# A change to a kernel

A Trainium2 kernel in raw Bass. Each change is traced through the code before it is run; then its result is given, and at the end why.

## The inputs

From the reference program:

~~~python
kernel_name = 'mk_seq_preln_d1_jaxref_r8_8492e7'
~~~

The reference program's inputs, by name, type and shape:

~~~text
L0_attn_x: float32 [2, 1024, 128]
L0_attn_h_filter: float32 [4, 128]
L0_attn_g_filter: float32 [4, 128]
L0_attn_h_synth: float32 [4, 128]
L0_attn_g_synth: float32 [4, 128]
L0_attn_norm_gamma: float32 [128]
L0_attn_norm_beta: float32 [128]
L0_ffn_gate_w: float32 [16, 128]
L0_ffn_up_w: float32 [16, 512, 128]
L0_ffn_up_b: float32 [16, 512]
L0_ffn_gw: float32 [16, 512, 128]
L0_ffn_gb: float32 [16, 512]
L0_ffn_down_w: float32 [16, 128, 512]
L0_ffn_down_b: float32 [16, 128]
L0_ffn_sh_gate_w: float32 [256, 128]
L0_ffn_sh_up_w: float32 [256, 128]
L0_ffn_sh_down_w: float32 [128, 256]
~~~

## The kernel

This version passes the check below. Parts that the changes do not touch are left out, as marked.

~~~python
from contextlib import ExitStack
import concourse.bass as bass
from concourse import mybir
ALU = mybir.AluOpType
ACT = mybir.ActivationFunctionType
AX = mybir.AxisListType
F32 = mybir.dt.float32
F16 = mybir.dt.float16
BF16 = mybir.dt.bfloat16
I32 = mybir.dt.int32
U32 = mybir.dt.uint32
U16 = mybir.dt.uint16
P = 128
LN_EPS = 1e-5
ATTN_EPS = 1e-6
HEAD = 8
def wavelet_attention_moe(nc, x, packed, weights, shared, down_b, out):
    NB, SEQ, C = x.shape
    TOK = NB * SEQ
    E, _, KINDS, FT, _ = weights.shape
    SHT = shared.shape[1] // KINDS
    CAP = -(-TOK * 2 // E)
    BLK = TOK // 256
    BPB = BLK // NB
    NT = TOK // P
    N1, N2 = SEQ // 2, SEQ // 4
    ROW = C + E
    GBUF = 6
    CH = CAP // P
    BITS = 30
    LOW = 14
    HI = 16
    h_rows = nc.dram_tensor("h_rows", [TOK, ROW], F32)
    ctx = ExitStack()
    with ctx:
        ctx.enter_context(nc.allow_low_precision(reason="exact integers"))
        def sb(name, shape, dt=F32):
            return ctx.enter_context(nc.sbuf_tensor(name, shape, dt))
        def sem(name):
            return ctx.enter_context(nc.semaphore(name))
        bank = [ctx.enter_context(nc.psum_tensor(f"bank{i}", [P, 512], F32)) for i in range(8)]
# ... lines 42 to 44 left out
        earlier = sb("earlier", [P, P], BF16)
# ... lines 46 to 50 left out
        taps = consts[:, 0:16]
# ... lines 52 to 59 left out
        diag = sb("diag", [P, 14, P])
# ... lines 61 to 71 left out
        at = [0]
        def carve(n, base=None):
            if base is not None:
                at[0] = base
            a = area[:, at[0]:at[0] + n]
            at[0] += n
            return a
        xn_tok = carve(2048, 0).rearrange("p (i c) -> p i c", i=NT)
        xp = carve(4 * 514).rearrange("p (r b n) -> p r b n", r=2, b=NB)
        l1p = carve(2 * 516).rearrange("p (b n) -> p b n", b=NB)
        h1p = carve(2 * 514).rearrange("p (b n) -> p b n", b=NB)
        r1p = carve(2 * 514).rearrange("p (b n) -> p b n", b=NB)
        h2p = carve(2 * 258).rearrange("p (b n) -> p b n", b=NB)
        ap_ = carve(2 * 258).rearrange("p (b n) -> p b n", b=NB)
        one_hi = carve(2048, 0).bitcast(F16).rearrange("p (n a e) -> p n a e", a=HI, e=8)
# ... lines 87 to 107 left out
        SGB = 1024 // CAP
        sgate_e = sgate[:, :, :].rearrange("p t n -> p (t n)").rearrange("p (s n) -> p s n", n=CAP)
        UP_BANKS = [bank[i] for i in (0, 1, 2, 6, 7)]
        def up_bank(q):
            return UP_BANKS[q % len(UP_BANKS)]
        stats = sb("stats", [P, NT, 6])
        mean_var = sb("mean_var", [P, NT, 2])
# ... lines 115 to 129 left out
        s_wT = [sem(f"s_wT{e}") for e in range(E)]
        s_shw = sem("s_shw")
        s_ident = sem("s_ident")
        s_pool = sem("s_pool")
        s_masks = sem("s_masks")
        s_diag = sem("s_diag")
        s_comb = sem("s_comb")
        s_rstd = sem("s_rstd")
        s_const = sem("s_const")
        s_shift = sem("s_shift")
        s_pad = sem("s_pad")
        s_xnv = sem("s_xnv")
        s_xna = sem("s_xna")
        s_h1 = sem("s_h1")
        s_h1a = sem("s_h1a")
        s_h2 = sem("s_h2")
        s_vT = sem("s_vT")
        s_kT = sem("s_kT")
        s_attn = sem("s_attn")
        s_attnT = sem("s_attnT")
        s_apv = sem("s_apv")
        s_apa = sem("s_apa")
        s_up2h = sem("s_up2h")
        s_up2 = sem("s_up2")
        s_r1v = sem("s_r1v")
        s_r1a = sem("s_r1a")
        s_stats = sem("s_stats")
        s_aff = sem("s_aff")
        s_x1b = sem("s_x1b")
        s_centre = sem("s_centre")
        s_gcp = sem("s_gcp")
# ... lines 161 to 165 left out
        s_xnT = sem("s_xnT")
        s_xp = sem("s_xp")
        s_l1 = sem("s_l1")
        s_l2 = sem("s_l2")
# ... lines 170 to 216 left out
        s_dve = sem("s_dve")
# ... lines 218 to 222 left out
        PHASE = ((1, 0), (0, 1), (1, 1), (0, 2))
        TAPS = (((0, 0), (1, 1), (2, 2)), ((3, 1), (4, 2)))
        def tap_sum(f, k):
            return (taps[:, 8 + 4 * f:9 + 4 * f], comb[:, f, 2:3], taps[:, 11 + 4 * f:12 + 4 * f],
                    comb[:, f, 0:1], comb[:, f, 1:2])[k]
        NORMS = [("x", 0), ("x", 1), ("t", 0), ("t", 1), ("x1", 0), ("t", 2), ("x1", 1), ("t", 3), ("x1", 2), ("x1", 3)]
        def norm_no(kind, g):
            return NORMS.index((kind, g)) + 1
        def norm_tiles_of(n):
            kind, g = NORMS[n - 1]
            return tiles(g) if kind == "x" else group(g)
        LAST = NT // 4 - 1
        def group(g):
            return slice(4 * g, 4 * g + 4)
        def psum_t(i):
            return bank[i // 4][:, (i % 4) * P:(i % 4 + 1) * P]
        def tiles(b):
            return slice(b * NT // NB, (b + 1) * NT // NB)
        ROUNDS = [b for b in range(BITS - LOW - 2, -1, -2)] + [b for b in range(LOW - 2, -1, -2)]
        PERIOD = 5
        ROUNDS_HIGH = (BITS - LOW) // 2
        def keys_of(r):
            return key[:, 0 if r < ROUNDS_HIGH else 2, :]
        block = ctx.enter_context(nc.Block())
        @block.sync
        def _(sp):
            def load_x(b):
                sp.dma_start(x_tok[:, tiles(b), :].rearrange("p (k r) c -> p k (r c)", r=2),
                             x_v[:, b * BPB:(b + 1) * BPB, :]).then_inc(s_x[b], 16)
            load_x(0)
            sp.dma_start(consts[:, :], packed).then_inc(s_const, 16)
            load_x(1)
            sp.dma_start(sh_wT[:, :, :], shared).then_inc(s_shw, 16)
            for e in range(E):
                sp.dma_start(wT[:, e, :, :, :], weights[e]).then_inc(s_wT[e], 16)
            for b in range(NB):
# ... lines 259 to 272 left out
        def _(pool):
            step = [0]
            def link(ins):
                step[0] += 1
                ins.then_inc(s_pool, 1)
                pool.wait_ge(s_pool, step[0])
# ... lines 279 to 281 left out
            pool.memset(half_pow[:, :], -0.5)
            pool.memset(xp[:, :, :, 0:1], 0.0)
            pool.memset(xp[:, :, :, N1 + 1:N1 + 2], 0.0)
            pool.memset(l1p[:, :, 0:1], 0.0)
            pool.memset(l1p[:, :, N1 + 1:N1 + 4], 0.0)
            pool.memset(vT[:, :, C:C + 1], 1.0)
            for band, n in ((h1p, N1), (r1p, N1), (h2p, N2), (ap_, N2)):
                pool.memset(band[:, :, 0:1], 0.0)
                last = pool.memset(band[:, :, n + 1:n + 2], 0.0)
            last.then_inc(s_pad, 1)
            link(pool.memset(same8[:, :], 1.0))
# ... lines 293 to 296 left out
            pool.tensor_copy(same8_bf[:, :], same8[:, :])
            pool.tensor_scalar(neg_half8[:, :], same8[:, :], -0.5, 0.0, ALU.mult, ALU.add)
            pool.memset(cnt[:, 4:6], 0.0)
            pool.memset(cnt[:, 6:7], float(P))
# ... lines 301 to 307 left out
            pool.iota(token_no[:, :], pattern=[[1, 2], [256, BLK], [0, E]], base=0, channel_multiplier=2,
                      allow_small_or_imprecise_dtypes=True).then_inc(s_masks, 1)
            def norm_scale(n):
                w = norm_tiles_of(n)
                pool.wait_ge(s_stats, n)
                pool.tensor_tensor(rstd[:, w], var_eps[:, w], half_pow[:, w], ALU.pow).then_inc(s_rstd, 1)
            for n in range(1, len(NORMS) + 1):
                norm_scale(n)
            def shared_add(n):
                pool.wait_ge(s_shdn, n + 1)
                x1_n = x1[:, group(n), :].rearrange("p i c -> p (i c)")
                pool.tensor_tensor(x1_n, sh_down[:, :], x1_n, ALU.add).then_inc(s_base, 1)
            for n in range(LAST + 1):
                for t in range(SHT):
                    pool.wait_ge(s_shsil, SHT * n + t + 1)
                    pool.wait_ge(s_shupe, SHT * n + t + 1)
                    if n >= 2:
                        pool.wait_ge(s_shout, n - 1)
                    pool.tensor_tensor(sh_hid[:, n % 2, t, :], sh_up[:, t, :], sgate[:, t, :], ALU.mult).then_inc(s_shhid, 1)
                if n:
                    shared_add(n - 1)
            def gather(e):
                g, k = divmod(e, 8)
                if e % 8 == 0:
                    pool.wait_ge(s_rows, g + 1)
                if e >= GBUF:
                    pool.wait_ge(s_eo, CH * (e - GBUF + 1))
                for c in range(CH):
                    pool.indirect_dma_start(out=gath[:, e % GBUF, c, :], out_offset=None, in_=h_rows[:, :],
                                            in_offset=bass.IndirectOffsetOnAxis(ap=rows[:, g, c, k:k + 1], axis=0),
                                            ).then_inc(s_gath[e % GBUF], 16)
            def scatter(e):
                g, k = divmod(e, 8)
                if e == 0:
                    pool.wait_ge(s_store, 16 * (NT // 4))
                else:
                    pool.wait_ge(s_scat, 16 * CH * e)
                for c in range(CH):
                    pool.wait_ge(s_eo, CH * e + c + 1)
                    pool.indirect_dma_start(out=out_rows, in_=eo[:, e % 2, c, :], in_offset=None,
                                            out_offset=bass.IndirectOffsetOnAxis(ap=rows[:, g, c, k:k + 1], axis=0),
                                            compute_op=ALU.add).then_inc(s_scat, 16)
# ... lines 350 to 358 left out
        def weigh(act, e):
            act.wait_ge(s_eb, e + 1)
            for c in range(CH):
                act.activation(eo[:, e % 2, c, :], eo[:, e % 2, c, :], ACT.Copy,
                               scale=gath[:, e % GBUF, c, C + e:C + e + 1]).then_inc(s_eo, 1)
        @block.scalar
        def _(act):
            def diagonals(first, scales):
                for k, scale in enumerate(scales):
                    last = act.activation(diag[:, first + k, :], ident[:, :], ACT.Copy, scale=scale)
                last.then_inc(s_diag, 1)
            def norm_tiles(those, dst, src):
                for i in those:
                    last = act.activation(dst(i), src(i), ACT.Identity, bias=shift[:, i:i + 1],
                                          scale=rstd[:, i:i + 1])
                return last
            def norm_x(b):
                act.wait_ge(s_shift, b + 1)
                norm_tiles(range(8 * b + 1, 8 * b + 8, 2), lambda i: xn_tok[:, i, :],
                           lambda i: x_tok[:, i, :]).then_inc(s_xna, 1)
            def keep_xp(b, r):
                act.wait_ge(s_xnT, 2 * b + r + 1)
                act.copy(xp[:, r, b, 1:N1 + 1], bank[2 * b + r][:, :]).then_inc(s_xp, 1)
            act.wait_ge(s_ident, 1)
            act.wait_ge(s_const, 16)
            diagonals(0, [taps[:, 4 + k:5 + k] for k in range(4)])
            act.wait_ge(s_gcp, 1)
            act.copy(gate_cT[:, :], bank[6][:, 0:E]).then_inc(s_gc, 1)
            norm_x(0)
            act.wait_ge(s_pad, 1)
            keep_xp(0, 0)
            keep_xp(0, 1)
            norm_x(1)
            keep_xp(1, 0)
            keep_xp(1, 1)
            act.wait_ge(s_comb, 1)
            diagonals(9, [tap_sum(1, k) for k in range(5)])
            diagonals(4, [tap_sum(0, k) for k in range(5)])
            for b in range(NB):
                act.wait_ge(s_h1, b + 1)
                act.copy(h1p[:, b, 1:N1 + 1], bank[4 + b][:, :]).then_inc(s_h1a, 1)
            act.wait_ge(s_l2, 1)
            act.activation(expf[:, :], l2f[:, :], ACT.Exp).then_inc(s_exp, 1)
            act.wait_ge(s_qvT, 1)
            act.copy(vT[:, :, 0:C], bank[6][:, :].rearrange("p (k c) -> p k c", k=4)).then_inc(s_vT, 1)
            act.wait_ge(s_qvT, 2)
            act.copy(kT[:, :], bank[7][:, :]).then_inc(s_kT, 1)
            act.wait_ge(s_attnT, 2)
            act.copy(ap_[:, 1, 1:N2 + 1], bank[7][:, 0:N2]).then_inc(s_apa, 1)
            for b in range(NB):
                act.wait_ge(s_up2, b + 1)
                act.copy(r1p[:, b, 2:N1 + 2:2], bank[5 + b][:, 0:N2]).then_inc(s_r1a, 1)
            def normalise_sum(g):
                act.wait_ge(s_shift, norm_no("t", g))
                norm_tiles(range(4 * g, 4 * g + 4), lambda i: x1[:, i, :], psum_t).then_inc(s_aff, 1)
            def features(g):
                act.wait_ge(s_shift, norm_no("x1", g))
                norm_tiles(range(4 * g, 4 * g + 4), lambda i: hrow[:, i, 0:C],
                           lambda i: x1[:, i, :]).then_inc(s_hna, 1)
            def keep_x1T(g):
                act.wait_ge(s_x1Tp, g + 1)
                act.copy(x1T[:, g % 2, :], bank[6 + g % 2][:, :]).then_inc(s_x1T, 1)
            def keep_hT(g):
                act.wait_ge(s_hTp, g + 1)
                act.copy(hT[:, group(g), :].rearrange("p i t -> p (i t)"), bank[6 + g % 2][:, :]).then_inc(s_hT, 1)
            normalise_sum(0)
            normalise_sum(1)
            keep_x1T(0)
            normalise_sum(2)
            features(0)
            keep_x1T(1)
            normalise_sum(3)
            features(1)
            keep_x1T(2)
            keep_x1T(3)
            act.wait_ge(s_scaled, 1)
            act.activation(sel[:, 0, :], logits[:, :], ACT.Sigmoid).then_inc(s_score, 1)
            features(2)
            keep_hT(0)
            features(3)
            act.wait_ge(s_score, 1)
            act.copy(hrow[:, :, C:ROW].rearrange("p (k r) e -> p k r e", r=2),
                     sel[:, 0, :].rearrange("p (r e k) -> p k r e", r=2, e=E)).then_inc(s_hrow, 1)
            def keep_down(n):
                act.wait_ge(s_shout, n + 1)
                if n:
                    act.wait_ge(s_base, n)
                act.copy(sh_down[:, :], bank[4][:, :]).then_inc(s_shdn, 1)
            def count_third(r):
                act.wait_ge(s_cand, r + 1)
                act.activation(below[:, :], keys_of(r), ACT.Sign, bias=search[:, 4:5], scale=-1.0,
                               accum_out=cnt[:, 2:3]).then_inc(s_cnta, 1)
            def keep_shared(n, part):
                t, kind = divmod(part, 2)
                if kind:
                    act.wait_ge(s_shu, SHT * n + t + 1)
                    act.copy(sh_up[:, t, :], bank[2 + t][:, :]).then_inc(s_shupe, 1)
                    return
                if n:
                    act.wait_ge(s_shhid, SHT * (n - 1) + t + 1)
                act.wait_ge(s_shg, SHT * n + t + 1)
                act.activation(sgate[:, t, :], bank[t][:, :], ACT.Silu).then_inc(s_shsil, 1)
            def keep_part(r):
                n, part = divmod(r, PERIOD)
                if part < 4:
                    keep_shared(n, part)
                elif n:
                    keep_down(n - 1)
# ... lines 467 to 477 left out
            for q in range(E * FT):
# ... lines 479 to 482 left out
                act.activation(sgate_e[:, q % SGB, :], up_bank(q)[:, CAP:2 * CAP], ACT.Silu,
                               bias=biasT[:, 1, j, e:e + 1]).then_inc(s_sil, 1)
                if j == 2 and e > 0:
                    weigh(act, e - 1)
            weigh(act, E - 1)
        @block.vector
        def _(dve):
            step = [0]
            def link(ins):
                step[0] += 1
                ins.then_inc(s_dve, 1)
                dve.wait_ge(s_dve, step[0])
            def row_stats(n, src):
                w = norm_tiles_of(n)
                for i in range(w.start, w.stop):
                    last = dve.bn_stats(stats[:, i, :], src(i))
                link(last)
                for i in range(w.start, w.stop):
                    last = dve.bn_aggr(mean_var[:, i, :], stats[:, i, :])
                link(last)
                dve.tensor_scalar(var_eps[:, w], mean_var[:, w, 1], LN_EPS, None, ALU.add).then_inc(s_stats, 1)
            def norm_shift(n):
                w = norm_tiles_of(n)
                dve.wait_ge(s_rstd, n)
                dve.scalar_tensor_tensor(shift[:, w], mean_var[:, w, 0], -1.0, rstd[:, w], ALU.mult, ALU.mult).then_inc(s_shift, 1)
            def norm_tiles(those, dst, src):
                for i in those:
                    last = dve.tensor_scalar(dst(i), src(i), rstd[:, i:i + 1], shift[:, i:i + 1], ALU.mult, ALU.add)
                return last
            dve.wait_ge(s_ident, 1)
            dve.tensor_reduce(pick[:, :], ident[:, :].rearrange("p (a e) -> p e a", e=8), AX.X, ALU.add)
            dve.tensor_scalar(centre[:, :], ident[:, :], -1.0 / C, None, ALU.add).then_inc(s_centre, 1)
            tok = lambda i: x_tok[:, i, :]
            dve.wait_ge(s_x[0], 16)
            row_stats(1, tok)
            dve.wait_ge(s_const, 16)
            syn = taps[:, 8:16].rearrange("p (f k) -> p f k", f=2)
            dve.tensor_tensor(comb[:, :, 0:1], syn[:, :, 0:1], syn[:, :, 1:2], ALU.add)
            dve.tensor_tensor(comb[:, :, 1:2], syn[:, :, 2:3], syn[:, :, 3:4], ALU.add)
# ... lines 522 to 528 left out
            for b in range(NB):
                dve.wait_ge(s_xp, 2 * b + 2)
                dst = l1p[:, b, 1:N1 + 1]
                for k, (r, o) in enumerate(PHASE):
                    src = xp[:, r, b, o:o + N1]
                    if k == 0:
                        ins = dve.tensor_scalar(dst, src, taps[:, 0:1], None, ALU.mult)
                    else:
                        ins = dve.scalar_tensor_tensor(dst, src, taps[:, k:k + 1], dst, ALU.mult, ALU.add)
                    if k < 3:
                        link(ins)
                ins.then_inc(s_l1, 1)
            dve.wait_ge(s_l1, NB)
            def level2(dst, t0, k):
                src = l1p[:, :, k:k + N1:2]
                if k == 0:
                    return dve.tensor_scalar(dst, src, taps[:, t0:t0 + 1], None, ALU.mult)
                return dve.scalar_tensor_tensor(dst, src, taps[:, t0 + k:t0 + k + 1], dst, ALU.mult, ALU.add)
            low2 = l2f[:, :].rearrange("p (b n) -> p b n", b=NB)
            high2 = h2p[:, :, 1:N2 + 1]
            for k in range(3):
                link(level2(low2, 0, k))
            level2(low2, 0, 3).then_inc(s_l2, 1)
            dve.wait_ge(s_l2, 1)
            link(dve.tensor_scalar(qf[:, :], l2f[:, :], 0.0, None, ALU.max))
            dve.wait_ge(s_exp, 1)
            dve.scalar_tensor_tensor(qf[:, :], expf[:, :], 1.0, qf[:, :], ALU.min, ALU.add).then_inc(s_q, 1)
            link(level2(high2, 4, 0))
            link(level2(high2, 4, 1))
            dve.wait_ge(s_masks, 1)
            dve.wait_ge(s_kv, 1)
            kv = bank[6][:, :].rearrange("p (b n) -> p b n", b=NB)
            for b in range(NB):
                dve.tensor_scalar(kvz[:, b, C:], same8[:, 0:P:HEAD], kv[:, b, C:C + 1], None, ALU.mult)
            dve.tensor_tensor(kvz[:, :, 0:C], kv[:, :, 0:C],
                              same8[:, :].unsqueeze(1).to_broadcast([P, NB, P]), ALU.mult).then_inc(s_kvm, 1)
            link(level2(high2, 4, 2))
            level2(high2, 4, 3).then_inc(s_h2, 1)
            dve.wait_ge(s_nd, 1)
            nd = [bank[6 + b][:, 0:2 * (C + 16)].rearrange("p (t c) -> p t c", t=2) for b in range(NB)]
            dve.tensor_scalar(rden[:, 0, :, :], nd[0][:, :, C:], ATTN_EPS, None, ALU.add)
            link(dve.tensor_scalar(rden[:, 1, :, :], nd[1][:, :, C:], ATTN_EPS, None, ALU.add))
            link(dve.reciprocal(rden[:, :, :, :], rden[:, :, :, :]))
            for b in range(NB):
                dve.tensor_tensor(attn_tok[:, b, :, :].rearrange("p t (h d) -> p t h d", d=HEAD),
                                  nd[b][:, :, 0:C].rearrange("p t (h d) -> p t h d", d=HEAD),
                                  rden[:, b, :, :].unsqueeze(3).to_broadcast([P, N2 // P, C // HEAD, HEAD]),
                                  ALU.mult).then_inc(s_attn, 1)
            dve.wait_ge(s_attnT, 1)
            dve.tensor_copy(ap_[:, 0, 1:N2 + 1], bank[6][:, 0:N2]).then_inc(s_apv, 1)
            dve.wait_ge(s_up2h, 1)
            for b in range(NB):
                dve.wait_ge((s_apv, s_apa)[b], 1)
                dst = r1p[:, b, 1:N1 + 1:2]
                for k, o in TAPS[0]:
                    ins = dve.scalar_tensor_tensor(dst, ap_[:, b, o:o + N2], tap_sum(0, k),
                                                   dst if k else bank[4][:, b * N2:(b + 1) * N2], ALU.mult, ALU.add)
                    if k < 2:
                        link(ins)
                ins.then_inc(s_r1v, 1)
            def add_beta(g):
                dve.tensor_tensor(x_tok[:, group(g), :], x_tok[:, group(g), :],
                                  beta_bc.unsqueeze(1).to_broadcast([P, 4, C]), ALU.add)
            def x1_t(i):
                return x1[:, i, :]
            def stats_of_sum(g):
                dve.wait_ge(s_up1, g + 1)
                row_stats(norm_no("t", g), psum_t)
            def block_out(g):
                dve.wait_ge(s_aff, g + 1)
                link(dve.tensor_tensor(x1[:, group(g), :], x1[:, group(g), :],
                                       gamma_bc.unsqueeze(1).to_broadcast([P, 4, C]), ALU.mult))
                dve.tensor_tensor(x1[:, group(g), :], x1[:, group(g), :], x_tok[:, group(g), :], ALU.add).then_inc(s_x1b, 1)
            def stats_of_x1(g):
                dve.wait_ge(s_x1b, g + 1)
                row_stats(norm_no("x1", g), x1_t)
# ... lines 605 to 623 left out
            dve.tensor_tensor(logits[:, :].rearrange("p (r e k) -> p r e k", r=2, e=E),
                              bank[4][:, 0:256].rearrange("p (r e k) -> p r e k", r=2, e=E),
                              rstd[:, :].rearrange("p (k r) -> p r k", r=2).unsqueeze(2).to_broadcast([P, 2, E, BLK]),
                              ALU.mult).then_inc(s_scaled, 1)
            dve.wait_ge(s_scT, 1)
            link(dve.tensor_copy(score2[:, :].rearrange("p (t r) -> p r t", r=2),
                                 bank[5][:, 0:256].rearrange("p (r t) -> p r t", r=2)))
            high, low1, both = (key[:, k, :] for k in range(3))
            link(dve.tensor_scalar(bits[:, 0, :], score2[:, :].bitcast(I32), LOW, None, ALU.arith_shift_right))
            dve.tensor_copy(high, bits[:, 0, :])
            thr, reached, cand, base, ktab, found = (search[:, a:b] for a, b in ((0, 1), (1, 2), (2, 5), (5, 8), (8, 11),
# ... lines 635 to 641 left out
            keys = high
            for r, bit in enumerate(ROUNDS):
                for k in range(2):
                    last = dve.tensor_scalar(junk[:, k, :], keys, cand[:, k:k + 1], 0.0, ALU.is_ge, ALU.add,
                                             accum_out=cnt[:, k:k + 1])
                last.then_inc(s_cnt, 1)
                if r == 0:
                    link(dve.tensor_scalar(bits[:, 1, :], score2[:, :].bitcast(I32), (1 << LOW) - 1, None, ALU.bitwise_and))
                    dve.tensor_scalar(low1, bits[:, 1, :], 1.0, None, ALU.add)
                if bit:
                    dve.wait_ge(s_dve, step[0])
                    link(dve.scalar_tensor_tensor(base, ktab, float(1 << (bit - 2)), thr.to_broadcast([P, 3]), ALU.mult, ALU.add))
                dve.wait_ge(s_tot, r + 1)
                link(dve.tensor_scalar(search[:, 11:14], bank[5][:, 509:512], float(CAP), 0.0, ALU.is_ge, ALU.add,
                                       accum_out=reached))
                if bit:
                    dve.scalar_tensor_tensor(cand, reached.to_broadcast([P, 3]), float(1 << bit), base, ALU.mult,
                                             ALU.add).then_inc(s_cand, 1)
                    dve.wait_ge(s_cand, r + 2)
                ins = dve.scalar_tensor_tensor(thr, reached, float(1 << bit), thr, ALU.mult, ALU.add)
                step[0] += 1
                ins.then_inc(s_dve, 1)
# ... lines 664 to 685 left out
            dve.scalar_tensor_tensor(slot_gt, scan_gt, bank[5][:, 510:511], gt, ALU.add, ALU.mult)
            dve.scalar_tensor_tensor(slot_eq, scan_eq, bank[5][:, 511:512], eq, ALU.add, ALU.mult).then_inc(s_pos, 1)
            dve.wait_ge(s_posT, 1)
            link(dve.tensor_scalar(slot_i[:, 0, :].rearrange("p (r k e) -> p r k e", r=2, k=BLK),
# ... lines 690 to 693 left out
            link(dve.tensor_copy(slot_h[:, :, :], slot_i[:, 1:3, :]))
            def one_hot(dst, k, g):
                part = slot_h[:, k, :].rearrange("p (n e) -> p n e", e=8)[:, g::2, :]
                for a in range(HI):
                    last = dve.tensor_scalar(dst[:, g::2, a, :], part, float(a), None, ALU.is_equal)
                return last
            def times_token(g):
                lo = one_lo[:, g::2, :, :]
                tok_g = token_no[:, :].rearrange("p (n e) -> p n e", e=8)[:, g::2, :]
                return dve.tensor_tensor(lo, lo, tok_g.unsqueeze(2).to_broadcast([P, NT, HI, 8]), ALU.mult)
            def own_expert(g):
                dve.wait_ge(s_tab, g + 1)
                link(dve.tensor_tensor(ext[:, 0:P].rearrange("p (b e) -> p b e", e=8),
                                       bank[6 + g][:, 0:P].rearrange("p (b e) -> p b e", e=8),
                                       pick[:, :].unsqueeze(1).to_broadcast([P, HI, 8]), ALU.mult))
                dve.tensor_reduce(itab[:, g * HI:(g + 1) * HI], ext[:, 0:P].rearrange("p (b e) -> p b e", e=8), AX.X,
                                  ALU.add).then_inc(s_itab, 1)
            def keep_table(g):
                dve.wait_ge(s_itT, g + 1)
                dve.tensor_copy(itabT[:, g * P:(g + 1) * P], bank[5][0:HI, 0:P]).then_inc(s_itTe, 1)
            def slot_rows(g):
                dve.wait_ge(s_spread, g + 1)
                link(dve.tensor_tensor(ext[:, P:2 * P].rearrange("p (g e a) -> p g e a", g=CH, e=8),
                                       bank[5][:, P:2 * P].rearrange("p (g a e) -> p g e a", g=CH, e=8),
                                       pick[:, :].unsqueeze(1).unsqueeze(1).to_broadcast([P, CH, 8, 8]), ALU.mult))
                dve.tensor_reduce(rows[:, g, :, :].rearrange("p c e -> p (c e)"),
                                  ext[:, P:2 * P].rearrange("p (m a) -> p m a", a=8), AX.X, ALU.add).then_inc(s_rows, 1)
# ... lines 721 to 732 left out
            def keep_x(e):
                dve.wait_ge(s_xsT, e + 1)
                if e >= 2:
                    dve.wait_ge(s_gu, FT * (e - 1))
                dve.tensor_copy(xselT[:, e % 2, :], bank[5][:, 0:CAP]).then_inc(s_xs, 1)
            def add_bias(e):
                dve.wait_ge(s_dn, e + 1)
                if e >= 2:
                    dve.wait_ge(s_scat, 16 * CH * (e - 1))
                dve.tensor_tensor(eo[:, e % 2, :, :], bank[3 + e % 2][:, 0:CAP].rearrange("p (c d) -> p c d", c=CH),
                                  down_b_bc[:, e, :].unsqueeze(1).to_broadcast([P, CH, C]), ALU.add).then_inc(s_eb, 1)
            dve.wait_ge(s_db_in, 16)
            keep_x(0)
            for q in range(E * FT):
# ... lines 747 to 750 left out
                dve.scalar_tensor_tensor(hidden[:, e % 2, j, :], up_bank(q)[:, 0:CAP], biasT[:, 0, j, e:e + 1],
                                         sgate_e[:, q % SGB, :], ALU.add, ALU.mult).then_inc(s_hid, 1)
                if j == 1 and e > 0:
                    add_bias(e - 1)
                if j == 2 and e + 1 < E:
                    keep_x(e + 1)
            add_bias(E - 1)
        @block.tensor
        def _(pe):
            pe.wait_ge(s_ident, 1)
            def stay_warm(n, spare):
                for _ in range(n):
                    pe.matmul(spare[:, 0:P], ident[:, :], ident[:, :], start=True, stop=True)
            stay_warm(18, bank[7])
            pe.wait_ge(s_centre, 1)
            pe.wait_ge(s_const, 16)
            pe.matmul(bank[6][:, 0:E], centre[:, :], gate_wT, start=True, stop=True).then_inc(s_gcp, 1)
            for b in range(NB):
                for r in range(2):
                    pe.wait_ge((s_xnv, s_xna)[r], b + 1)
                    for k in range(BPB):
                        last = pe.transpose(bank[2 * b + r][:, k * P:(k + 1) * P], xn_tok[:, 2 * (b * BPB + k) + r, :],
                                            ident[:, :])
                    last.then_inc(s_xnT, 1)
            pe.wait_ge(s_diag, 1)
            for b in range(NB):
                pe.wait_ge(s_xp, 2 * b + 2)
                for k, (r, o) in enumerate(PHASE):
                    last = pe.matmul(bank[4 + b][:, :], diag[:, k, :], xp[:, r, b, o:o + N1], start=(k == 0), stop=(k == 3))
                last.then_inc(s_h1, 1)
            def place(n, t):
                blk, par = divmod(4 * n + t, 2)
                return blk // BPB, par, (blk % BPB) * P, bank[n][:, t * P:(t + 1) * P]
            def add_xn(n):
                pe.wait_ge(s_xp, 2 * (n // 2) + 2)
                for t in range(4):
                    b, par, m0, dst = place(n, t)
                    pe.matmul(dst, xp[:, par, b, m0 + 1:m0 + 1 + P], ident[:, :], start=(t == 0), stop=False,
                              skip_group_check=True)
            def synth(n, those, band, d0):
                for t in those:
                    b, par, m0, dst = place(n, t)
                    for k, o in TAPS[par]:
                        last = pe.matmul(dst, band[:, b, m0 + o:m0 + o + P], diag[:, d0 + k, :], start=False,
                                         stop=(d0 == 4 and o == 2), skip_group_check=True)
                return last
            def synth2_high(n, those=range(4)):
                pe.wait_ge(s_h1a, n // 2 + 1)
                pe.wait_ge(s_diag, 2)
                synth(n, those, h1p, 9)
            def synth2_low(n):
                pe.wait_ge(s_diag, 3)
                pe.wait_ge(s_r1v, n // 2 + 1)
                pe.wait_ge(s_r1a, n // 2 + 1)
                synth(n, range(4), r1p, 4).then_inc(s_up1, 1)
            pe.wait_ge(s_l2, 1)
            for k in range(4):
                last = pe.transpose(bank[6][:, k * P:(k + 1) * P], l2f[:, k * P:(k + 1) * P], ident[:, :])
            last.then_inc(s_qvT, 1)
            add_xn(0)
            pe.wait_ge(s_q, 1)
            for k in range(4):
                last = pe.transpose(bank[7][:, k * P:(k + 1) * P], qf[:, k * P:(k + 1) * P], ident[:, :])
            last.then_inc(s_qvT, 1)
            add_xn(1)
            pe.wait_ge(s_vT, 1)
            pe.wait_ge(s_kT, 1)
            for b in range(NB):
                for k in range(2):
                    i = 2 * b + k
                    last = pe.matmul(bank[6][:, b * 256:b * 256 + C + 1], kT[:, i * P:(i + 1) * P], vT[:, i, 0:C + 1],
                                     start=(k == 0), stop=(k == 1))
            last.then_inc(s_kv, 1)
            add_xn(2)
            pe.wait_ge(s_kvm, 1)
            for b in range(NB):
                for t in range(2):
                    o = (2 * b + t) * P
                    last = pe.matmul(bank[6 + b][:, t * (C + 16):(t + 1) * (C + 16)], qf[:, o:o + P], kvz[:, b, :],
                                     start=True, stop=True)
            last.then_inc(s_nd, 1)
            add_xn(3)
            synth2_high(0)
            def synth1_odd(b, band, d0):
                for k, o in TAPS[1]:
                    last = pe.matmul(bank[5 + b][:, 0:N2], diag[:, d0 + k, :], band[:, b, o:o + N2],
                                     start=(d0 == 9 and k == 3), stop=(d0 == 4 and o == 2), skip_group_check=True)
                return last
            pe.wait_ge(s_h2, 1)
            pe.wait_ge(s_h1a, 2)
            for k, o in TAPS[0]:
                last = pe.matmul(bank[4][:, :], diag[:, 9 + k, :], h2p[:, :, o:o + N2], start=(k == 0), stop=(o == 2))
            last.then_inc(s_up2h, 1)
            synth1_odd(0, h2p, 9)
            for b in range(NB):
                pe.wait_ge(s_attn, b + 1)
                for t in range(2):
                    last = pe.transpose(bank[6 + b][:, t * P:(t + 1) * P], attn_tok[:, b, t, :], ident[:, :])
                last.then_inc(s_attnT, 1)
            pe.wait_ge(s_diag, 3)
            pe.wait_ge(s_apv, 1)
            synth1_odd(0, ap_, 4).then_inc(s_up2, 1)
            synth1_odd(1, h2p, 9)
            pe.wait_ge(s_apa, 1)
            synth1_odd(1, ap_, 4).then_inc(s_up2, 1)
            synth2_high(1)
            synth2_low(0)
            synth2_low(1)
            for n in (2, 3):
                synth2_high(n)
                synth2_low(n)
            def features_T(n):
                pe.wait_ge(s_hna, n + 1)
                if n == 0:
                    pe.wait_ge(s_x1T, LAST + 1)
                if n >= 2:
                    pe.wait_ge(s_hT, n - 1)
                for t in range(4):
                    last = pe.transpose(bank[6 + n % 2][:, t * P:(t + 1) * P], hrow[:, 4 * n + t, 0:C], ident[:, :])
                last.then_inc(s_hTp, 1)
            def turn_x1(n):
                pe.wait_ge(s_x1b, n + 1)
                if n >= 2:
                    pe.wait_ge(s_x1T, n - 1)
                for t in range(4):
                    last = pe.transpose(bank[6 + n % 2][:, t * P:(t + 1) * P], x1[:, 4 * n + t, :], ident[:, :])
                last.then_inc(s_x1Tp, 1)
            def router(n):
                pe.wait_ge(s_x1T, n + 1)
                for t in range(4):
                    blk, par = divmod(4 * n + t, 2)
                    o = par * P + blk
                    last = pe.matmul(bank[4][:, o:par * P + P:BLK], x1T[:, n % 2, t * P:(t + 1) * P], gate_cT[:, :],
                                     start=True, stop=True)
                return last
            WARM_T = (8, 8, 2, 4)
            WARM_1 = 2
            WARM_I, WARM_E, WARM_S, WARM_L, WARM_C = 0, 0, 3, 3, 3
# ... lines 889 to 903 left out
            def count(n):
                pe.wait_ge(s_cand, n)
                pe.matmul(bank[5][:, 509:512], same8_bf[:, :], cnt[:, 4:7], start=True, stop=False, skip_group_check=True)
                pe.wait_ge(s_cnta, n)
                pe.matmul(bank[5][:, 511:512], neg_half8[:, :], cnt[:, 2:3], start=False, stop=False, skip_group_check=True)
                pe.wait_ge(s_cnt, n)
                pe.matmul(bank[5][:, 509:511], same8_bf[:, :], cnt[:, 0:2], start=False, stop=True,
                          skip_group_check=True).then_inc(s_tot, 1)
            def shared_up(n, t, kind):
                if n:
                    pe.wait_ge((s_shsil, s_shupe)[kind], SHT * (n - 1) + t + 1)
                pe.wait_ge(s_hT, n + 1)
                rhs = hT[:, 4 * n:4 * n + 4, :].rearrange("p i t -> p (i t)")
                pe.matmul(bank[2 * kind + t][:, :], sh_wT[:, 2 * kind + t, :], rhs, start=True,
                          stop=True).then_inc((s_shg, s_shu)[kind], 1)
            def shared_down(n, t):
                pe.wait_ge(s_shhid, SHT * (n + 1))
                if n:
                    pe.wait_ge(s_shdn, n)
                for k in range(SHT):
                    last = pe.matmul(bank[4][:, t * P:(t + 1) * P], sh_hid[:, n % 2, k, t * P:(t + 1) * P], sh_wT[:, 4 + k, :],
                                     start=(k == 0), stop=(k == SHT - 1))
                if t == 3:
                    last.then_inc(s_shout, 1)
# ... lines 928 to 930 left out
            for r in range(len(ROUNDS)):
                count(r + 1)
                n, part = divmod(r, PERIOD)
                if n < LAST and part < 4:
                    shared_up(n, part // 2, part % 2)
                    if n:
# ... lines 937 to 941 left out
            pe.matmul(bank[5][:, 511:512], same8_bf[:, :], cnt[:, 0:1], start=True, stop=False)
            pe.matmul(bank[5][:, 511:512], earlier[:, :], cnt[:, 1:2], start=False, stop=True).then_inc(s_tot, 1)
            pe.wait_ge(s_pos, 1)
            for r in range(2):
# ... lines 946 to 952 left out
            def table(g):
                pe.wait_ge(s_hot, g + 1)
                for i in range(NT):
                    n = 2 * i + g
                    last = pe.matmul(bank[6 + g][:, 0:P], one_hi[:, n, :, :].rearrange("p a e -> p (a e)"),
                                     one_lo[:, n, :, :].rearrange("p b e -> p (b e)"), start=(i == 0), stop=(i == NT - 1))
                last.then_inc(s_tab, 1)
            def turn_table(g):
                pe.wait_ge(s_itab, g + 1)
                pe.transpose(bank[5][0:HI, 0:P], itab[:, g * HI:(g + 1) * HI], ident[:, :]).then_inc(s_itT, 1)
            def spread(g):
                pe.wait_ge(s_itTe, g + 1)
                pe.matmul(bank[5][:, P:2 * P], sel_lo[:, :], itabT[:, g * P:(g + 1) * P], start=True,
                          stop=True).then_inc(s_spread, 1)
            table(0)
            turn_table(0)
# ... lines 969 to 975 left out
            def turn_x(e):
                pe.wait_ge(s_gath[e % GBUF], 16 * CH * (e // GBUF + 1))
                if e == 0:
                    pe.wait_ge(s_rows, 2)
                else:
                    pe.wait_ge(s_xs, e)
                for c in range(CH):
                    last = pe.transpose(bank[5][:, c * P:(c + 1) * P], gath[:, e % GBUF, c, 0:C], ident[:, :])
                last.then_inc(s_xsT, 1)
            LAG = 3
# ... lines 986 to 1002 left out
            for q in range(E * FT):
# ... lines 1004 to 1010 left out
                pe.matmul(up_bank(q)[:, CAP:2 * CAP], wT[:, e, 1, j, :], xselT[:, e % 2, :], start=True,
                          stop=True).then_inc(s_gu, 1)
                if q >= LAG:
                    down(q - LAG)
# ... lines 1015 to 1018 left out
_OUTS = [((2, 1024, 128), 'float32')]
def _laid_out(inputs):
# ... lines 1021 to 1024 left out
    E, F, D = ffn("up_w").shape
# ... lines 1026 to 1038 left out
def kernel(**inputs):
# ... lines 1040 to 1045 left out
    for name, a in _laid_out(inputs).items():
        arrays[f"in_{name}_dram"] = a
        args.append(nc.dram_tensor(f"in_{name}_dram", a.shape, _mybir.dt.from_np(a.dtype), kind="ExternalInput").ap())
    for i, (shape, dtype) in enumerate(_OUTS):
        dt = _mybir.dt.from_np(_np.dtype(dtype))
        args.append(nc.dram_tensor(f"out_{i}_dram", shape, dt, kind="ExternalOutput").ap())
# ... lines 1052 to 1055 left out
~~~

## The check

Each version is built for the chip and then run in the instruction-level simulator with its race detector on. The run must end, and the outputs must be finite and agree with the reference within bounds. A version can fail by a data race, a semaphore race, a deadlock, NaN or inf, wrong values, a read of memory that it has not written, or a refusal by the build. The simulator fills memory that was never written with NaN and refuses most reads of bytes that still belong to an earlier tile.

## Change 1, to the kernel above

~~~diff
--- before.py
+++ after.py
@@ -142,6 +142,7 @@
         s_xna = sem("s_xna")
         s_h1 = sem("s_h1")
         s_h1a = sem("s_h1a")
+        s_h1v = sem("s_h1v")
         s_h2 = sem("s_h2")
         s_vT = sem("s_vT")
         s_kT = sem("s_kT")
@@ -240,6 +241,7 @@
             return slice(b * NT // NB, (b + 1) * NT // NB)
         ROUNDS = [b for b in range(BITS - LOW - 2, -1, -2)] + [b for b in range(LOW - 2, -1, -2)]
         PERIOD = 5
+        EVEN_BANK = (bank[4], bank[7])
         ROUNDS_HIGH = (BITS - LOW) // 2
         def keys_of(r):
             return key[:, 0 if r < ROUNDS_HIGH else 2, :]
@@ -394,9 +396,8 @@
             act.wait_ge(s_comb, 1)
             diagonals(9, [tap_sum(1, k) for k in range(5)])
             diagonals(4, [tap_sum(0, k) for k in range(5)])
-            for b in range(NB):
-                act.wait_ge(s_h1, b + 1)
-                act.copy(h1p[:, b, 1:N1 + 1], bank[4 + b][:, :]).then_inc(s_h1a, 1)
+            act.wait_ge(s_h1, 1)
+            act.copy(h1p[:, 0, 1:N1 + 1], bank[4][:, :]).then_inc(s_h1a, 1)
             act.wait_ge(s_l2, 1)
             act.activation(expf[:, :], l2f[:, :], ACT.Exp).then_inc(s_exp, 1)
             act.wait_ge(s_qvT, 1)
@@ -428,11 +429,11 @@
             features(0)
             keep_x1T(1)
             normalise_sum(3)
-            features(1)
             keep_x1T(2)
             keep_x1T(3)
             act.wait_ge(s_scaled, 1)
             act.activation(sel[:, 0, :], logits[:, :], ACT.Sigmoid).then_inc(s_score, 1)
+            features(1)
             features(2)
             keep_hT(0)
             features(3)
@@ -544,6 +545,12 @@
                 if k == 0:
                     return dve.tensor_scalar(dst, src, taps[:, t0:t0 + 1], None, ALU.mult)
                 return dve.scalar_tensor_tensor(dst, src, taps[:, t0 + k:t0 + k + 1], dst, ALU.mult, ALU.add)
+            def high1(k):
+                r, o = PHASE[k]
+                dst, src = h1p[:, 1, 1:N1 + 1], xp[:, r, 1, o:o + N1]
+                if k == 0:
+                    return dve.tensor_scalar(dst, src, taps[:, 4:5], None, ALU.mult)
+                return dve.scalar_tensor_tensor(dst, src, taps[:, 4 + k:5 + k], dst, ALU.mult, ALU.add)
             low2 = l2f[:, :].rearrange("p (b n) -> p b n", b=NB)
             high2 = h2p[:, :, 1:N2 + 1]
             for k in range(3):
@@ -553,8 +560,10 @@
             link(dve.tensor_scalar(qf[:, :], l2f[:, :], 0.0, None, ALU.max))
             dve.wait_ge(s_exp, 1)
             dve.scalar_tensor_tensor(qf[:, :], expf[:, :], 1.0, qf[:, :], ALU.min, ALU.add).then_inc(s_q, 1)
-            link(level2(high2, 4, 0))
-            link(level2(high2, 4, 1))
+            for k in range(3):
+                link(level2(high2, 4, k))
+            level2(high2, 4, 3).then_inc(s_h2, 1)
+            link(high1(0))
             dve.wait_ge(s_masks, 1)
             dve.wait_ge(s_kv, 1)
             kv = bank[6][:, :].rearrange("p (b n) -> p b n", b=NB)
@@ -562,8 +571,8 @@
                 dve.tensor_scalar(kvz[:, b, C:], same8[:, 0:P:HEAD], kv[:, b, C:C + 1], None, ALU.mult)
             dve.tensor_tensor(kvz[:, :, 0:C], kv[:, :, 0:C],
                               same8[:, :].unsqueeze(1).to_broadcast([P, NB, P]), ALU.mult).then_inc(s_kvm, 1)
-            link(level2(high2, 4, 2))
-            level2(high2, 4, 3).then_inc(s_h2, 1)
+            link(high1(1))
+            link(high1(2))
             dve.wait_ge(s_nd, 1)
             nd = [bank[6 + b][:, 0:2 * (C + 16)].rearrange("p (t c) -> p t c", t=2) for b in range(NB)]
             dve.tensor_scalar(rden[:, 0, :, :], nd[0][:, :, C:], ATTN_EPS, None, ALU.add)
@@ -574,15 +583,16 @@
                                   nd[b][:, :, 0:C].rearrange("p t (h d) -> p t h d", d=HEAD),
                                   rden[:, b, :, :].unsqueeze(3).to_broadcast([P, N2 // P, C // HEAD, HEAD]),
                                   ALU.mult).then_inc(s_attn, 1)
+            high1(3).then_inc(s_h1v, 1)
             dve.wait_ge(s_attnT, 1)
             dve.tensor_copy(ap_[:, 0, 1:N2 + 1], bank[6][:, 0:N2]).then_inc(s_apv, 1)
-            dve.wait_ge(s_up2h, 1)
             for b in range(NB):
+                dve.wait_ge(s_up2h, b + 1)
                 dve.wait_ge((s_apv, s_apa)[b], 1)
                 dst = r1p[:, b, 1:N1 + 1:2]
                 for k, o in TAPS[0]:
                     ins = dve.scalar_tensor_tensor(dst, ap_[:, b, o:o + N2], tap_sum(0, k),
-                                                   dst if k else bank[4][:, b * N2:(b + 1) * N2], ALU.mult, ALU.add)
+                                                   dst if k else EVEN_BANK[b][:, 0:N2], ALU.mult, ALU.add)
                     if k < 2:
                         link(ins)
                 ins.then_inc(s_r1v, 1)
@@ -773,11 +783,10 @@
                                             ident[:, :])
                     last.then_inc(s_xnT, 1)
             pe.wait_ge(s_diag, 1)
-            for b in range(NB):
-                pe.wait_ge(s_xp, 2 * b + 2)
-                for k, (r, o) in enumerate(PHASE):
-                    last = pe.matmul(bank[4 + b][:, :], diag[:, k, :], xp[:, r, b, o:o + N1], start=(k == 0), stop=(k == 3))
-                last.then_inc(s_h1, 1)
+            pe.wait_ge(s_xp, 2)
+            for k, (r, o) in enumerate(PHASE):
+                last = pe.matmul(bank[4][:, :], diag[:, k, :], xp[:, r, 0, o:o + N1], start=(k == 0), stop=(k == 3))
+            last.then_inc(s_h1, 1)
             def place(n, t):
                 blk, par = divmod(4 * n + t, 2)
                 return blk // BPB, par, (blk % BPB) * P, bank[n][:, t * P:(t + 1) * P]
@@ -795,7 +804,7 @@
                                          stop=(d0 == 4 and o == 2), skip_group_check=True)
                 return last
             def synth2_high(n, those=range(4)):
-                pe.wait_ge(s_h1a, n // 2 + 1)
+                pe.wait_ge((s_h1a, s_h1v)[n // 2], 1)
                 pe.wait_ge(s_diag, 2)
                 synth(n, those, h1p, 9)
             def synth2_low(n):
@@ -803,16 +812,28 @@
                 pe.wait_ge(s_r1v, n // 2 + 1)
                 pe.wait_ge(s_r1a, n // 2 + 1)
                 synth(n, range(4), r1p, 4).then_inc(s_up1, 1)
+            def synth1_even(b):
+                for k, o in TAPS[0]:
+                    last = pe.matmul(EVEN_BANK[b][:, 0:N2], diag[:, 9 + k, :], h2p[:, b, o:o + N2], start=(k == 0),
+                                     stop=(o == 2))
+                last.then_inc(s_up2h, 1)
+            def synth1_odd(b, band, d0):
+                for k, o in TAPS[1]:
+                    last = pe.matmul(bank[5 + b][:, 0:N2], diag[:, d0 + k, :], band[:, b, o:o + N2],
+                                     start=(d0 == 9 and k == 3), stop=(d0 == 4 and o == 2), skip_group_check=True)
+                return last
+            add_xn(0)
+            add_xn(1)
             pe.wait_ge(s_l2, 1)
             for k in range(4):
                 last = pe.transpose(bank[6][:, k * P:(k + 1) * P], l2f[:, k * P:(k + 1) * P], ident[:, :])
             last.then_inc(s_qvT, 1)
-            add_xn(0)
+            add_xn(2)
             pe.wait_ge(s_q, 1)
             for k in range(4):
                 last = pe.transpose(bank[7][:, k * P:(k + 1) * P], qf[:, k * P:(k + 1) * P], ident[:, :])
             last.then_inc(s_qvT, 1)
-            add_xn(1)
+            add_xn(3)
             pe.wait_ge(s_vT, 1)
             pe.wait_ge(s_kT, 1)
             for b in range(NB):
@@ -821,7 +842,7 @@
                     last = pe.matmul(bank[6][:, b * 256:b * 256 + C + 1], kT[:, i * P:(i + 1) * P], vT[:, i, 0:C + 1],
                                      start=(k == 0), stop=(k == 1))
             last.then_inc(s_kv, 1)
-            add_xn(2)
+            synth2_high(0, range(2))
             pe.wait_ge(s_kvm, 1)
             for b in range(NB):
                 for t in range(2):
@@ -829,18 +850,10 @@
                     last = pe.matmul(bank[6 + b][:, t * (C + 16):(t + 1) * (C + 16)], qf[:, o:o + P], kvz[:, b, :],
                                      start=True, stop=True)
             last.then_inc(s_nd, 1)
-            add_xn(3)
-            synth2_high(0)
-            def synth1_odd(b, band, d0):
-                for k, o in TAPS[1]:
-                    last = pe.matmul(bank[5 + b][:, 0:N2], diag[:, d0 + k, :], band[:, b, o:o + N2],
-                                     start=(d0 == 9 and k == 3), stop=(d0 == 4 and o == 2), skip_group_check=True)
-                return last
+            synth2_high(0, range(2, 4))
             pe.wait_ge(s_h2, 1)
-            pe.wait_ge(s_h1a, 2)
-            for k, o in TAPS[0]:
-                last = pe.matmul(bank[4][:, :], diag[:, 9 + k, :], h2p[:, :, o:o + N2], start=(k == 0), stop=(o == 2))
-            last.then_inc(s_up2h, 1)
+            pe.wait_ge(s_h1a, 1)
+            synth1_even(0)
             synth1_odd(0, h2p, 9)
             for b in range(NB):
                 pe.wait_ge(s_attn, b + 1)
@@ -850,12 +863,13 @@
             pe.wait_ge(s_diag, 3)
             pe.wait_ge(s_apv, 1)
             synth1_odd(0, ap_, 4).then_inc(s_up2, 1)
+            pe.wait_ge(s_apa, 1)
+            synth1_even(1)
+            synth2_low(0)
+            synth2_high(1)
+            synth2_low(1)
             synth1_odd(1, h2p, 9)
-            pe.wait_ge(s_apa, 1)
             synth1_odd(1, ap_, 4).then_inc(s_up2, 1)
-            synth2_high(1)
-            synth2_low(0)
-            synth2_low(1)
             for n in (2, 3):
                 synth2_high(n)
                 synth2_low(n)
~~~

### Trace

1. The hunks in order.
- New semaphore `s_h1v`.
- New `EVEN_BANK = (bank[4], bank[7])`.
- Scalar: the `h1p` copy shrinks to b=0 from bank 4, with one `s_h1a`.
- Scalar: `features(1)` moves past `keep_x1T(2)`, `keep_x1T(3)` and the Sigmoid.
- Vector: new `high1(k)` reads `xp[:, r, 1]` and writes `h1p[:, 1]`.
- Vector: all four `level2(high2, ...)` steps come before the kv wait, and `high1(0..3)` are spread around kv and attention, ending in `s_h1v`.
- Vector: the even `r1p` loop waits `s_up2h` at b+1 and reads `EVEN_BANK[b][:, 0:N2]`.
- Tensor: the level-1 high matmul runs for b=0 only; bank 5 is dropped.
- Tensor: `synth2_high` waits `(s_h1a, s_h1v)[n // 2]`; `synth1_even` is new; `add_xn` is hoisted; `synth2_high(0)` is split; `synth1_even(1)` and `synth1_odd(1, ...)` are reordered.

2. `high1` arithmetic. The removed matmul for b=1 used `diag[:, k, :]` from `diagonals(0, [taps[:, 4 + k:5 + k] ...])` over `PHASE`. `high1` takes `xp[:, r, 1, o:o + N1]` with the same `PHASE[k]` and `taps[:, 4 + k:5 + k]`: k=0 is (1,0), k=1 (0,1), k=2 (1,1), k=3 (0,2). For k=3 the slice is 2:514, exactly the row end. The sum is the same. Operands are fp32 SBUF tensors and a [P,1] scalar, legal on VectorE.

3. Are the bytes `high1` reads written? VectorE has executed `dve.wait_ge(s_xp, 2 * b + 2)` for b=1, so value 4, which covers `keep_xp(1, 0)` and `keep_xp(1, 1)`. The pads of `xp` come from Pool before `s_pad`, and ScalarE waits `s_pad` before the first `keep_xp`. `taps` is behind VectorE's `s_const` wait.

4. Is the in-place chain ordered? The Trainium skill's VectorE page warns that its drain does not make a same-engine read-after-write safe. Here `link(high1(0))`, `link(high1(1))` and `link(high1(2))` each wait on `s_dve` before the next step, and `high1(3).then_inc(s_h1v, 1)` feeds only PE. The moved `level2(high2, 4, k)` has links for k=0,1,2, and k=3 increments `s_h2`. `high1(0)` following that unlinked step touches `h1p`, not `h2p`. No hazard remains.

5. Does PE read `h1p[:, 1]` only after it is written? `synth2_high(2)` and `(3)` have n//2=1 and wait `s_h1v >= 1`; `synth2_high(0)` and `(1)` wait `s_h1a >= 1`. The `h1p` pads reach PE through `s_pad` → ScalarE → `s_h1a`. `s_h1` now gets one increment against one wait of 1. The old `s_h1a` wait of 2 is replaced by 1.

6. Hoisted `add_xn`. `add_xn(0)` and `(1)` wait `s_xp >= 2`, freeing banks 0 and 1 after `keep_xp(0, ...)`; `add_xn(2)` and `(3)` wait 4, freeing banks 2 and 3. Each first tile has `start=(t == 0)`, clearing the bank's bits, and later writes use disjoint columns. `synth2_high(0, range(2))` and `range(2, 4)` write bank 0 columns 0:256 and 256:512 with `start=False`, adding onto tiles already laid down. No other group uses banks 0–3 meanwhile, so splitting the call leaves the sums intact.

7. `synth1_even(0)` writes bank 4, columns 0:256. ScalarE's read of bank 4 must end first: PE waits `s_h1a >= 1`. `h2p` is behind `s_h2`, with pads by the same `s_pad` chain, and diag 9..11 behind `s_diag >= 2` from `synth2_high(0)`. Start at k=0, stop at o=2. VectorE then waits `s_up2h >= 1` and reads bank 4, the same 256 columns. `synth1_odd(0)` writes bank 5, which no longer has a level-1 occupant, and its first tap (k=3) has start set.

8. `synth1_even(1)` uses bank 7. Prior occupant: the attention transposes for b=1 in columns 0:256, read by ScalarE's `act.copy(ap_[:, 1, ...], bank[7][:, 0:N2])`, which increments `s_apa`. The preceding line is `pe.wait_ge(s_apa, 1)`. VectorE's earlier reads of bank 7 as `nd[1]` end before `s_attn` 2, which PE waited for before those transposes. VectorE reads the new sum after `s_up2h >= 2`; both increments come from PE in issue order, and the Trainium skill's TensorE page says matmuls complete in program order, so value 2 means the bank 7 group. Its next printed writer is `turn_x1(1)`, after `s_x1b` 2, which follows the r1v loop on VectorE. Could an unseen warm-up in lines 889–903 hit bank 7 early? PE has already waited `s_r1v >= 2` in `synth2_low(2)`, so VectorE's read is over.

9. `synth1_odd(1, ...)` is delayed and writes bank 6. Its prior reader is VectorE's copy to `ap_[:, 0]`, covered by PE's `s_apv` wait. Both halves are now adjacent, start at k=3, then accumulate. ScalarE reads bank 6 after `s_up2 >= 2`; bank 6 is next overwritten by `turn_x1(0)`, behind `s_x1b` 1 ← `s_aff` 1 ← `normalise_sum(0)`, which ScalarE issues after both r1a copies. PE itself waits `s_r1a >= 2` in `synth2_low(2)`.

10. Can the new order close a cycle? PE: `s_attn` 2 → transposes → `s_apv` → `synth1_odd(0, ap_)` → `s_apa` → `synth1_even(1)` → `synth2_low(0)`. ScalarE reaches `s_apa` on `s_attnT` 2, then r1a b=0 on `s_up2` 1. VectorE copies on `s_attnT` 1, then b=0 on `s_up2h` 1, giving `s_r1v` 1. `synth2_low(0)` and `(1)` need only `s_r1v` 1 and `s_r1a` 1. Then `s_up2` 2 releases r1a b=1, and `s_up2h` 2 is already issued for r1v b=1. `stats_of_sum(0)` comes later on VectorE and is not needed by any of these. Earlier, `high1(0)` precedes the `s_kv` wait but needs nothing from PE. Every wait has an earlier producer.

11. `features(1)` after the Sigmoid. It needs `s_shift >= 7`; the logits scaling uses all of `rstd`, so its norms are past. Its source x1 group 1 is next altered in the printed code by Pool's `shared_add(1)`, gated by `s_shdn`, which comes from ScalarE's later `keep_down`. `s_hna` still counts groups 0,1,2,3 in order. Could PE wait for `features_T(1)` before the router that feeds `s_scaled`? The call order of the router is in lines 889–903, left out. `features_T(0)` waits `s_x1T >= 4`, the very value `router(3)` needs, and `features_T(2)` already depended on `features(2)` after the Sigmoid, so at least the later calls follow the router. The position of `features_T(1)` is not printed; nothing printed makes a cycle.

12. Space: one semaphore, no buffer and no new PSUM tensor; `EVEN_BANK` names existing banks. Shapes match: out [128,256], moving [128,256], fp32.

13. Weighing: no fault follows from the printed lines. The riskiest new access is `synth1_even(1)` over bank 7, closed by `pe.wait_ge(s_apa, 1)` before it and `dve.wait_ge(s_up2h, b + 1)` at its reader. The remaining doubt is the unseen place of `features_T(1)`, which would be a deadlock if before the last router. The forecast is a pass.

Verdict before the run: it passes the check (chance of passing: 85 in 100).

### Result

The version passed the check.

## Why change 1 passed

A near version failed with a data race:

~~~text
PsumBankConflict: PSUM bank conflict (core 0): PE WRITE(bank4) and the earlier DVE READ(bank4) both use PSUM bank 4, partitions 0-31, and nothing orders them: the earlier instruction is DVE instruction #81 and engine PE is only synchronized with DVE instructions through #80.
[cut]
~~~

From that version to this one:

~~~diff
--- before.py
+++ after.py
@@ -242,4 +242,5 @@
         ROUNDS = [b for b in range(BITS - LOW - 2, -1, -2)] + [b for b in range(LOW - 2, -1, -2)]
         PERIOD = 5
+        EVEN_BANK = (bank[4], bank[7])
         ROUNDS_HIGH = (BITS - LOW) // 2
         def keys_of(r):
@@ -592,5 +593,5 @@
                 for k, o in TAPS[0]:
                     ins = dve.scalar_tensor_tensor(dst, ap_[:, b, o:o + N2], tap_sum(0, k),
-                                                   dst if k else bank[4][:, b * N2:(b + 1) * N2], ALU.mult, ALU.add)
+                                                   dst if k else EVEN_BANK[b][:, 0:N2], ALU.mult, ALU.add)
                     if k < 2:
                         link(ins)
@@ -814,5 +815,5 @@
             def synth1_even(b):
                 for k, o in TAPS[0]:
-                    last = pe.matmul(bank[4][:, b * N2:(b + 1) * N2], diag[:, 9 + k, :], h2p[:, b, o:o + N2], start=(k == 0),
+                    last = pe.matmul(EVEN_BANK[b][:, 0:N2], diag[:, 9 + k, :], h2p[:, b, o:o + N2], start=(k == 0),
                                      stop=(o == 2))
                 last.then_inc(s_up2h, 1)
@@ -863,4 +864,5 @@
             pe.wait_ge(s_apv, 1)
             synth1_odd(0, ap_, 4).then_inc(s_up2, 1)
+            pe.wait_ge(s_apa, 1)
             synth1_even(1)
             synth2_low(0)
@@ -868,5 +870,4 @@
             synth2_low(1)
             synth1_odd(1, h2p, 9)
-            pe.wait_ge(s_apa, 1)
             synth1_odd(1, ap_, 4).then_inc(s_up2, 1)
             for n in (2, 3):
~~~

The tightest place is where `synth1_even(1)` puts its sum while VectorE may still be reading the sum of `synth1_even(0)`. The rule comes from the skill's PSUM page and the message: two engines may not access one bank and quadrant at once, even at disjoint columns.

The near version wrote `bank[4][:, b * N2:(b + 1) * N2]`, so the b=1 matmuls went to columns 256:512 of bank 4. VectorE's b=0 read of columns 0:256 (likely #81) follows its `s_apv` copy (likely #80), and PE had waited only for `s_apv`, which fits "only synchronized with DVE instructions through #80". The write is a `synth1_even(1)` matmul: it is the only bank 4 write that the repair moves away.

`EVEN_BANK = (bank[4], bank[7])` now parts the two halves. Bank 7's last reader, `act.copy(ap_[:, 1, 1:N2 + 1], bank[7][:, 0:N2])`, is ordered by the `pe.wait_ge(s_apa, 1)` moved before `synth1_even(1)`. VectorE reads bank 7 after `s_up2h` reaches 2.

The kernel before the change filled both halves of bank 4 in one matmul group before `s_up2h`, so no write of that sum followed VectorE's first read of it. Bank 7 without the moved wait is not run.

On a chip. No chip run of this version is shown, and a pass in the simulator leaves that open.

The trace in hindsight. The forecast was right. Step 8 decided it: bank 7, the `s_apa` wait, and the reader's `s_up2h` 2. It did not say that bank 4 would have conflicted, though its facts close that risk.

Step 10 has a small false phrase: "need only `s_r1v` 1 and `s_r1a` 1". `synth2_low` also waits `s_diag` 3, already met by PE's earlier wait, so the order found still stands.

Steps 8 and 11 touched left-out lines 889–903. The pass settles, for the simulator, the doubt that `features_T(1)` could deadlock.

To carry over. When a PSUM result is split into halves that one engine reads while TensorE fills the other, check whether both halves share a bank and quadrant, and which wait orders the second write after each earlier reader of its bank.
